# A change to a kernel

A Trainium2 kernel in raw Bass. Each change is traced through the code before it is run; then its result is given, and at the end why.

## The inputs

From the reference program:

~~~python
kernel_name = 'mk_perceiver_d1_seqx_r4_5b818a'
~~~

The reference program's inputs, by name, type and shape:

~~~text
x: float32 [2, 256, 256]
ctx_1024: float32 [2, 4096, 256]
L0_xattn_w_q: float32 [256, 1024]
L0_xattn_w_k: float32 [256, 1024]
L0_xattn_w_v: float32 [256, 1024]
L0_xattn_w_o: float32 [1024, 256]
L0_attn_wq: float32 [256, 256]
L0_attn_wk: float32 [256, 256]
L0_attn_wv: float32 [256, 256]
L0_attn_wo: float32 [256, 256]
L0_ffn_Wg: float32 [256, 8]
L0_ffn_bg: float32 [8]
L0_ffn_W1: float32 [8, 256, 256]
L0_ffn_b1: float32 [8, 256]
L0_ffn_W2: float32 [8, 256, 256]
L0_ffn_b2: float32 [8, 256]
~~~

## The kernel

This version passes the check below. Parts that the changes do not touch are left out, as marked.

~~~python
import math
from contextlib import ExitStack
import concourse.bass as bass
from concourse import mybir
FP32 = mybir.dt.float32
FP16 = mybir.dt.float16
BF16 = mybir.dt.bfloat16
ALU = mybir.AluOpType
ACT = mybir.ActivationFunctionType
AX = mybir.AxisListType
P = 128
B, TQ, TK, D = 2, 256, 4096, 256
T = B * TQ
NT = T // P
NC = D // P
XH, XD = 16, 64
HP = XH // 2
STEPS = HP * B
ORDER = tuple((i // 2, i % 2) for i in range(STEPS - 6)) + tuple(
# ... lines 20 to 22 left out
KCH = TK // 512
CS = 512 // P
# ... lines 25 to 36 left out
SCORE_BANKS = ((0, 1), (3, 4))
ACC = 2
FREE = 3
PK = 4
# ... lines 41 to 51 stand in the diff
OUT_AT, NORM_AT, OT_AT, Y_AT = 4, 5, 6, 9
BY_ACT = (0, 2, 3)
# ... lines 54 to 56 left out
VALUES_AT = {0: (1, (0,)), 1: (1, (1,)), 2: (2, (0, 1)), 3: (3, (0, 1)), 4: (4, (0, 1)), 6: (5, (0, 1)),
# ... lines 58 to 60 left out
UNIT_AT = {10 + u: u for u in range(16)}
# ... lines 62 to 75 left out
UNIT_BANKS = ((6, 3), (0, 2))
# ... lines 77 to 81 left out
AW = XD + 2
PSHIFT = 6.0 * math.log(2.0) / XSCALE
def perceiver(nc, x, ctx, wq, wk, wv, wo, aq, ak, av, ao, gw, gb, w1, b1, w2, b2, out):
    stack = ExitStack()
    def sb(name, shape, dt=FP32):
        return stack.enter_context(nc.sbuf_tensor(name, shape, dt))
    def sem(name):
        return stack.enter_context(nc.semaphore(name))
    with stack:
        ps = stack.enter_context(nc.psum_tensor("ps", [P, 8, 512], FP32))
        ctx_hi = sb("ctx_hi", [P, B, NC, TK], FP16)
        ctx_lo = sb("ctx_lo", [P, B, NC, TK], FP16)
        k_p = sb("k_p", [P, B, 2, TK], FP16)
        q_hi = sb("q_hi", [P, 3, TQ], FP16)
# ... lines 96 to 101 stand in the diff
        psums = sb("psums", [P, B, 2, 2, TQ])
        o_acc = sb("o_acc", [P, 2, 2, AW])
# ... lines 104 to 107 left out
        x_sb = sb("x_sb", [P, NT, D])
# ... lines 109 to 111 left out
        wk_hi = sb("wk_hi", [P, B, NC, P], FP16)
        wk_lo = sb("wk_lo", [P, B, NC, P], FP16)
# ... lines 114 to 119 left out
        ident = sb("ident", [P, P])
# ... lines 121 to 125 left out
        stage = (probs[:, :, :, :].rearrange("p (n a) h q -> p n (a h q)", n=2)
                 .rearrange("p n (t c) -> p n t c", c=D),
                 k_p[:, 1, :, :].rearrange("p i k -> p (i k)").bitcast(FP32)
                 .rearrange("p (n t c) -> p n t c", n=2, c=D))
        last_raw = sb("last_raw", [P, CS, D])
        raw1 = [m[:, 1, :, :].rearrange("p c k -> p (c k)").bitcast(FP32)
                .rearrange("p (c u d) -> p c u d", c=NC, d=D) for m in (ctx_hi, ctx_lo)]
        p_raw = probs[:, 0:NX, :, :]
        p_hi = probs[:, NX:NP, :, :].rearrange("p n h q -> p (n h q)").bitcast(FP16) \
# ... lines 135 to 141 stand in the diff
                      for m in (spare[:, 0:4096], hi32[:, 4096:8192]))
        w_raw = hi32[:, 0:4096]
        a_raw = lo32[:, 0:2048].rearrange("p (w t n) -> p w t n", w=4, t=NC)
        aqk_T = lo32[:, 2048:4096].rearrange("p (w c h d) -> p w c h d", w=2, c=NC, h=SH)
        avo_T = lo32[:, 0:1024].rearrange("p (w c n) -> p w c n", w=2, c=NC)
        k32 = k_p[:, :, :, :].rearrange("p b i k -> p (b i k)").bitcast(FP32)
        qkx = spare[:, 4096:8192].bitcast(FP16).rearrange("p (w i g t) -> p w i g t", w=2, i=2, g=4)
# ... lines 149 to 196 left out
        s_const = sem("s_const")
        s_x = sem("s_x")
        s_ctx = [sem(f"s_ctx{i}") for i in range(KCH)]
        s_raw = [sem(f"s_raw{i}") for i in range(KCH)]
        s_wqk = [sem("s_wqk0"), sem("s_wqk1")]
        s_wv = [sem("s_wv0"), sem("s_wv1")]
        s_wo = [sem("s_wo0"), sem("s_wo1")]
        s_ln = sem("s_ln")
# ... lines 205 to 216 stand in the diff
        s_wvl = sem("s_wvl")
        s_q = sem("s_q")
# ... lines 219 to 225 left out
        s_kh = sem("s_kh")
# ... lines 227 to 230 left out
        s_kl = sem("s_kl")
# ... lines 232 to 237 left out
        s_vl = sem("s_vl")
# ... lines 239 to 294 left out
        s_hm = sem("s_hm")
        s_dv = sem("s_dv")
# ... lines 297 to 312 stand in the diff
            return g // 4 * len(BY_ACT) + BY_ACT.index(g % 4) + 1
        def score_bank(n, pair, h):
# ... lines 315 to 317 left out
        def out_bank(n):
            return {STEPS - 2: FREE, STEPS - 3: SIDE}.get(n, PV)
# ... lines 320 to 332 left out
        def tail_sp(sp):
            sp.dma_start(gw_sb[:, :, :], gw.rearrange("(c p) e -> p c e", p=P)).then_inc(s_small, 16)
            sp.dma_start(gb_sb[:, :], gb.rearrange("(a e) -> a e", a=1)).then_inc(s_small, 16)
            sp.wait_ge(s_yx, STEPS)
            sp.dma_start(b1_raw[:, :], b1.rearrange("e (i p) -> (e i) p", p=P)).then_inc(s_small, 16)
            sp.dma_start(b2_sb[:, :], b2).then_inc(s_small, 16)
            for b in range(B):
                sp.wait_ge(s_x1, B + b + 1)
                sp.dma_start(out.rearrange("b (t p) c -> b p t c", p=P)[b, :, :, :],
                             x_sb[:, 2 * b:2 * b + 2, :]).then_inc(s_out, 16)
            sp.wait_ge(s_out, B * 16)
        def tail_constants(pool):
            for i, tile in enumerate((sel[:, :, :], sel_b[:, :, :], gather[:, :])):
                nc.gpsimd.memset(tile, 0.0).then_inc(s_tc, 1)
                pool.wait_ge(s_tc, i + 1)
            nc.gpsimd.memset(ones1[:, :], 1.0).then_inc(s_tc, 1)
            done = 4
            nc.gpsimd.memset(head_rows[:, :], 1.0).then_inc(s_tc, 1)
            for base, step, mult in ((0, -32, 1), (15, 32, -1)):
                done += 1
                pool.wait_ge(s_tc, done)
                nc.gpsimd.affine_select(out=head_rows[:, :], in_=head_rows[:, :],
                                        compare_op=ALU.is_ge, fill=0.0, base=base,
                                        pattern=[[step, 4]], channel_multiplier=mult) \
                    .then_inc(s_tc, 1)
            pool.wait_ge(s_tc, done + 1)
            for i, r in enumerate((16, 17)):
                nc.gpsimd.tensor_copy(sel[:, i, r:P:32], head_rows[:, :])
            nc.gpsimd.tensor_copy(gather[:, 112:128].rearrange("p (j r) -> p j r", r=4),
                                  head_rows[:, :].unsqueeze(2).to_broadcast([P, 4, 4]))
            nc.gpsimd.affine_select(out=sel_b[:, :, :], in_=sel_b[:, :, :], compare_op=ALU.not_equal,
                                    fill=1.0, base=0, pattern=[[-1, E], [0, P]],
                                    channel_multiplier=1).then_inc(s_tc, 1)
            pool.wait_ge(s_tc, done + 2)
            for e in range(E):
                i = nc.gpsimd.memset(rank[:, :, e], float(E - e))
            i.then_inc(s_tc, 1)
# ... lines 370 to 375 left out
        def place_product(pool, product):
            parts = ((0, 0), (0, 1), (1, 0), (0, 2), (1, 1), (2, 0))[product]
# ... lines 378 to 385 left out
        def tail_pool(pool):
# ... lines 387 to 395 left out
            for i in range(B * LAST):
                pool.wait_ge(s_hh, i + 1)
                nc.gpsimd.tensor_tensor(hid_p[:, i % 4, 1, :], hid_m[:, i % 4, :],
                                        hid_p[:, i % 4, 0, :], ALU.subtract).then_inc(s_hl, 1)
# ... lines 400 to 410 left out
        def take_turned(act, w):
            act.wait_ge(s_at, w + 1)
            if w < 2:
                if w == 0:
                    act.wait_ge(s_vone, 1)
                nc.scalar.activation(
                    aqk_T[:, w, :, :, 0:SD].rearrange("p c h d -> p (c h) d"),
                    ps[:, SIDE, :].rearrange("p (h d) -> p h d", d=SD),
                    ACT.Copy, scale=(1.0, -2.0)[w]).then_inc(s_ac, 1)
            else:
                nc.scalar.activation(avo_T[:, w - 2, :, :].rearrange("p c n -> p (c n)"),
                                     ps[:, SIDE, :], ACT.Copy).then_inc(s_ac, 1)
        def transposes_batch(pe, b):
            if b == 0:
                pe.wait_ge(s_vl, DONE0 * KCH + XT_IN + 1)
# ... lines 426 to 436 left out
        def qk(pe, i, b):
            w, g = divmod(i, 4)
            if b == 0:
                pe.wait_ge(s_vl, (DONE0 + 1) * KCH + i + 1)
# ... lines 441 to 495 left out
        def distances(pe, m, b, g, kt, jj):
# ... lines 497 to 503 left out
            keys = slice((2 * b + kt) * P, (2 * b + kt + 1) * P)
# ... lines 505 to 508 left out
            for i, (k_part, q_part) in enumerate(((0, 0), (0, 1), (1, 0))):
                for j in (2 * jj, 2 * jj + 1):
                    rows, bank = slice(32 * j, 32 * j + 32), UNIT_BANKS[b][jj] + j % 2
                    pe.matmul(ps[:, bank, 0:TQ], qkx[rows, 1, k_part, g, keys],
                              qkx[rows, 0, q_part, g, queries], start=(i == 0), stop=(i == 2))
            for j in (2 * jj, 2 * jj + 1):
                rows, bank = slice(32 * j, 32 * j + 32), UNIT_BANKS[b][jj] + j % 2
# ... lines 516 to 691 left out
        def expert_quarter(k):
            parts = (w1_p, w2_p)[k // 4]
# ... lines 694 to 696 left out
        def split_experts_high(act, k):
# ... lines 698 to 702 left out
            raw, high, _ = expert_quarter(k)
            nc.scalar.activation(high, raw, ACT.Copy, scale=ES).then_inc(s_eh, 1)
        def split_experts_low(dve, k):
            dve.wait_ge(s_eh, k + 1)
            raw, high, low = expert_quarter(k)
# ... lines 708 to 846 left out
        def row_vectors(dve):
# ... lines 848 to 863 left out
            sign, value, first, temp = (rvec[:, i:i + 1] for i in range(6, 10))
# ... lines 865 to 911 left out
        def ratios(dve, m, gg, b, kt, jj):
# ... lines 913 to 924 left out
            part = head_part(gg, kt, slice(2 * jj, 2 * jj + 2)).rearrange("p (h q) -> p h q", h=2)
            nc.vector.tensor_scalar(part, pair[:, :, 0:TQ], 0.0, None, ALU.max).then_inc(s_rt, 1)
            dve.wait_ge(s_rt, 2 * m + 1)
            nc.vector.scalar_tensor_tensor(part, pair[:, :, TQ:2 * TQ], 1e6, part,
                                           ALU.min, ALU.mult).then_inc(s_rt, 1)
        def tail_dve(dve, variance, normalised):
# ... lines 931 to 936 left out
            def take_turned(n, b, bank):
                dve.wait_ge(s_xt, NC + B + n)
                nc.vector.tensor_copy(xnT[:, :, b * TQ:(b + 1) * TQ],
                                      ps[:, bank, :].rearrange("p (c t) -> p c t", c=NC)).then_inc(s_xc, 1)
            def take_normalised(b):
                dve.wait_ge(s_xt, NC + B + 2 * b + 2)
# ... lines 943 to 947 left out
                nc.vector.tensor_tensor(xnT_p[:, 1, :, cols], turned, xnT_p[:, 0, :, cols],
                                        ALU.subtract).then_inc(s_xl, 1)
# ... lines 950 to 989 left out
            def shifted_logits(b):
                tiles = slice(2 * b, 2 * b + 2)
# ... lines 992 to 996 left out
            def first_best(b):
                tiles = slice(2 * b, 2 * b + 2)
# ... lines 999 to 1010 left out
            def masked(k):
# ... lines 1012 to 1016 left out
                nc.vector.tensor_tensor(hid_m[:, k % 4, :], hid[:, k % 4, :],
                                        ps[:, MASK_BANKS[k // NC % E], 0:TQ],
                                        ALU.mult).then_inc(s_hm, 1)
            def add_experts(b):
                dve.wait_ge(s_yo, LAST * (b + 1))
                nc.vector.scalar_tensor_tensor(
                    x_sb[:, 2 * b:2 * b + 2, :].rearrange("p t c -> p (t c)"), ps[:, SUM_BANKS[b], :],
                    1.0 / ES, x_sb[:, 2 * b:2 * b + 2, :].rearrange("p t c -> p (t c)"),
                    ALU.mult, ALU.add).then_inc(s_x1, 1)
# ... lines 1026 to 1048 left out
        def _(sp):
            wqk_cols = [w.rearrange("(c p) n -> p c n", p=P) for w in (wq, wk)]
            wv_cols = wv.rearrange("(c p) n -> p c n", p=P)
            def load_wqk(par, hp):
                for i, w in enumerate(wqk_cols):
                    sp.dma_start(wqk_raw[:, par, i, :, :], w[:, :, bass.ds(hp * P, P)]) \
                        .then_inc(s_wqk[par], 16)
            def load_wv(par, hp):
                sp.dma_start(wv_raw[:, par, :, :], wv_cols[:, :, bass.ds(hp * P, P)]) \
                    .then_inc(s_wv[par], 16)
            def load_wo(par, hp):
                sp.dma_start(wo_raw[:, par, :], wo[bass.ds(hp * P, P), :]).then_inc(s_wo[par], 16)
# ... lines 1061 to 1078 stand in the diff
            def step(n):
                par, (hp, b) = n % 2, ORDER[n]
                if n + 2 < STEPS:
                    sp.wait_ge(s_q, n + 1)
                    sp.wait_ge(s_wkl, n + 1)
                    load_wqk(par, ORDER[n + 2][0])
# ... lines 1085 to 1089 left out
                if n == DONE0:
                    sp.wait_ge(s_v, DONE0 * KCH)
                    for i, w in enumerate((aq, ak, av, ao)):
                        sp.dma_start(a_raw[:, i, :, :], w.rearrange("(t p) n -> p t n", p=P)) \
                            .then_inc(s_aw, 16)
                    load_experts(w1)
                if not more_after(n):
# ... lines 1097 to 1102 stand in the diff
        def _(pe):
            def transposes_x():
                pe.wait_ge(s_ln, LN)
                for c in range(NC):
                    for t in range(NT):
# ... lines 1108 to 1134 stand in the diff
                for c in range(NC):
                    mm = pe.matmul(ps[:, PV if n else MX, 0:TQ], wqk_raw[:, par, 0, c, :],
                                   xnT[:, c, b * TQ:(b + 1) * TQ],
                                   start=(c == 0), stop=(c == NC - 1))
                mm.then_inc(s_q, 1)
# ... lines 1140 to 1167 stand in the diff
                for t in [2 * half + i for half in halves for i in range(2)]:
                    toks = slice((CS * j + t) * P, (CS * j + t + 1) * P)
                    k = 0
                    for c in range(NC):
                        for y, w in ((ctx_hi, wv_hi), (ctx_hi, wv_lo), (ctx_lo, wv_hi)):
                            mm = pe.matmul(ps[:, bank, t * P:(t + 1) * P], y[:, b, c, toks],
                                           w[:, par, c, :], start=(k == 0), stop=(k == 5))
                            k += 1
                if 1 in halves:
                    mm.then_inc(s_v, 1)
            def maxima(u, n, par):
                j, t = divmod(u, 2)
                pe.wait_ge(s_kh, n * KCH + j + 1)
                if u == 0:
                    pe.wait_ge(s_qh, n + 1)
                if n:
                    pe.wait_ge(s_red, n * NU + u)
                else:
                    at_least(pe, s_red, u - 1)
                if (n, u) == (0, 0):
# ... lines 1188 to 1195 stand in the diff
                    pe.wait_ge(s_te, STEPS - 2)
                if n == STEPS - 1 and t == 0 and j == Y_IN + 1:
                    pe.wait_ge(s_ya, STEPS - 2)
                bank = MX if n or t == 0 else SCORE_BANKS[0][0]
                for h in range(2):
                    rows = slice(64 * h, 64 * h + 64)
                    mm = pe.matmul(ps[:, bank + 1 - h, :], q_hi[rows, n % 3, t * P:(t + 1) * P],
                                   k_p[rows, par, 0, 512 * j:512 * (j + 1)], start=True, stop=True)
                mm.then_inc(s_mx, 1)
# ... lines 1205 to 1209 left out
            def turn_output(n):
# ... lines 1211 to 1214 left out
                else:
                    pe.wait_ge(s_vl, min((n + 1) * KCH + OT_IN + 1, STEPS * KCH))
# ... lines 1217 to 1221 left out
            def project_o(n, par):
                if n == STEPS - 3:
                    pe.wait_ge(s_red, (STEPS - 1) * NU + 2 * Y_IN + 2)
                elif n < STEPS - 2:
                    pe.wait_ge(s_vl, (n + 1) * KCH + Y_IN + 1)
# ... lines 1227 to 1239 left out
            def scores(n, pair, par):
                for k in range(2):
                    s = 2 * pair + k
                    keys, cols = slice(s * P, (s + 1) * P), slice(k * TQ, (k + 1) * TQ)
                    for i, (k_part, q_part) in enumerate(((0, q_hi), (0, q_lo), (1, q_hi))):
                        for h in range(2):
                            rows = slice(64 * h, 64 * h + 64)
                            mm = pe.matmul(ps[:, score_bank(n, pair, h), cols], k_p[rows, par, k_part, keys],
                                           q_part[rows, n % 3, :], start=False, stop=(i == 2),
                                           skip_group_check=True)
                mm.then_inc(s_sc, 1)
            def scores_begin(n):
                pe.wait_ge(s_mr, n + 1)
                pe.wait_ge(s_kl, n * KCH + KCH)
                pe.wait_ge(s_ql, n + 1)
                if n == 0:
                    pe.wait_ge(s_kl, KCH + 1)
            def values_bank_free(n, q):
# ... lines 1258 to 1265 stand in the diff
                    pe.wait_ge(s_ya, n)
                if n + 2 < STEPS and q == Q_IN + 1:
# ... lines 1268 to 1274 left out
            def pv(g, s, n):
# ... lines 1276 to 1278 left out
                if s % CS == 0:
                    pe.wait_ge(s_vl, n * KCH + s // CS + 1)
                for h in range(2):
                    for t in range(2):
# ... lines 1283 to 1285 left out
                        pe.matmul(out, p_hi[:, s % NP, h, queries], value[:, XD:2 * XD + 1],
                                  start=(s == 0 and h == 0 and t == 0), stop=False,
                                  skip_group_check=True)
# ... lines 1289 to 1298 left out
            def step(n):
                par, b, first = n % 2, ORDER[n][1], n == 0
                for q in range(PERIODS):
# ... lines 1302 to 1311 left out
                    project_v(q, n, par, b, PV)
                    m, j = divmod((n + 1) * KCH + q + 1, KCH)
                    if m < STEPS:
                        pe.wait_ge(s_red, (n + 1) * NU + 2 * q + 2)
                        project_k(j, m, m % 2, ORDER[m][1], MX)
# ... lines 1317 to 1324 stand in the diff
                    if q == PERIODS - 1:
                        max_rows(n + 1)
                    if n == STEPS - 2 and q == OT_IN:
                        turn_output(n - 1)
# ... lines 1329 to 1336 stand in the diff
                        qk(pe, q, 0)
                    if q == Q_IN and n + 2 < STEPS:
                        project_q(n + 2, par, ORDER[n + 2][1])
# ... lines 1340 to 1346 left out
            def last_step(n):
                par, b = n % 2, ORDER[n][1]
                units = attn_units()
                def beside(s):
# ... lines 1351 to 1359 left out
                    if s in UNIT_AT:
                        m, gg, _, i, kt, jj = units[UNIT_AT[s]]
                        distances(pe, m, 0, i, kt, jj)
                for pair in range(PAIRS_A_STEP):
# ... lines 1364 to 1369 left out
                    q, half = divmod(pair, 2)
                    if pair in VALUES_AT:
                        j, parts = VALUES_AT[pair]
                        values_bank_free(n, j)
                        project_v(j, n, par, b, PV, parts)
# ... lines 1375 to 1402 stand in the diff
            for s in range(SLOTS - 4, SLOTS):
                pv((STEPS - 1) * SLOTS + s, s, STEPS - 1)
            tail_pe(pe, lambda: turn_output(STEPS - 1), lambda: project_o(STEPS - 1, 1))
        @block.scalar
        def _(act):
# ... lines 1408 to 1412 left out
            def split_v(n, par):
                act.wait_ge(s_wv[par], load_count(n, par, 16))
                at_least(act, s_v, (n - 1) * KCH)
                nc.scalar.activation(wv_hi[:, par, :, :], wv_raw[:, par, :, :], ACT.Copy,
                                     scale=WS).then_inc(s_wvh, 1)
            def take_q(n):
                act.wait_ge(s_q, n + 1)
                nc.scalar.activation(q_hi[:, n % 3, :], ps[:, PV if n else MX, 0:TQ], ACT.Copy) \
                    .then_inc(s_qh, 1)
            def take_k(j, n, par, bank):
                act.wait_ge(s_k, n * KCH + j + 1)
                nc.scalar.activation(k_p[:, par, 0, 512 * j:512 * (j + 1)], ps[:, bank, :], ACT.Copy) \
                    .then_inc(s_kh, 1)
            def take_v(j, n, bank):
                act.wait_ge(s_v, n * KCH + j + 1)
                at_least(act, s_pv, n * SLOTS + CS * (j - NV + 1))
                nc.scalar.activation(v_sb[:, j % NV, :, :, XD:2 * XD],
                                     ps[:, bank, :].rearrange("p (t h d) -> p t h d", t=CS, h=2),
                                     ACT.Copy).then_inc(s_vc, 1)
            def take_turned_output(n):
                act.wait_ge(s_tt, n + 1)
                at_least(act, s_yx, n)
                nc.scalar.activation(o_turn[:, :], ps[:, out_bank(n), 0:TQ], ACT.Copy).then_inc(s_te, 1)
            def take_max(n):
# ... lines 1437 to 1453 stand in the diff
                at_least(act, s_lo, 2 * done - NX + 2)
                for h in heads:
# ... lines 1456 to 1465 left out
            def step(n):
                par, first = n % 2, n == 0
                for q in range(PERIODS):
# ... lines 1469 to 1477 left out
                    take_v(q, n, PV)
                    high(n, s + 2)
                    m, j = divmod((n + 1) * KCH + q + 1, KCH)
                    if m < STEPS:
# ... lines 1482 to 1496 stand in the diff
                        take_q(n + 2)
                    if n == DONE0 and q == ROOT_IN:
# ... lines 1499 to 1506 left out
            def last_step(n):
# ... lines 1508 to 1514 left out
                for pair in range(PAIRS_A_STEP):
                    exponentials(n, pair, (0, 1))
                    beside(2 * pair)
                    q, half = divmod(pair, 2)
                    high(n, 2 * pair)
                    if pair in VALUES_AT and 1 in VALUES_AT[pair][1]:
                        take_v(VALUES_AT[pair][0], n, PV)
# ... lines 1522 to 1544 stand in the diff
            for n in range(STEPS - 1):
# ... lines 1546 to 1549 left out
        def _(dve):
# ... lines 1551 to 1553 left out
            def variance(i, tiles):
                for t in range(NT)[tiles]:
                    last = nc.vector.bn_stats(stats[:, t, :], x_sb[:, t, :])
                ln_link(last, LN * i + 1)
                for t in range(NT)[tiles]:
                    last = nc.vector.bn_aggr(mv[:, t, :], stats[:, t, :])
# ... lines 1560 to 1562 left out
            def normalised(i, tiles):
# ... lines 1564 to 1571 left out
                for t in range(NT)[tiles]:
                    last = nc.vector.tensor_scalar(xn[:, t, :], x_sb[:, t, :], mv[:, t, 0:1],
                                                   rstd[:, t:t + 1], ALU.subtract, ALU.mult)
                last.then_inc(s_ln, 1)
# ... lines 1576 to 1582 left out
            def split_k(n, par):
                dve.wait_ge(s_wkh, n + 1)
                low_part(wk_lo[:, par, :, :], wqk_raw[:, par, 1, :, :], wk_hi[:, par, :, :]) \
                    .then_inc(s_wkl, 1)
            def split_v(n, par):
                dve.wait_ge(s_wvh, n + 1)
                low_part(wv_lo[:, par, :, :], wv_raw[:, par, :, :], wv_hi[:, par, :, :]) \
                    .then_inc(s_wvl, 1)
            def take_q(n):
                dve.wait_ge(s_qh, n + 1)
                nc.vector.tensor_tensor(q_lo[:, n % 3, :], ps[:, PV if n else MX, 0:TQ], q_hi[:, n % 3, :],
                                        ALU.subtract).then_inc(s_ql, 1)
            def take_k(j, n, par, bank):
                keys = slice(512 * j, 512 * (j + 1))
                dve.wait_ge(s_kh, n * KCH + j + 1)
                nc.vector.tensor_tensor(k_p[:, par, 1, keys], ps[:, bank, :], k_p[:, par, 0, keys],
                                        ALU.subtract).then_inc(s_kl, 1)
            def maxima(u, n):
                j, t = divmod(u, 2)
                dve.wait_ge(s_mx, n * NU + u + 1)
                if u == 0:
                    at_least(dve, s_mn, n)
                bank = MX if n or t == 0 else SCORE_BANKS[0][0]
                nc.vector.tensor_reduce(m_part[:, j, t, :], ps[:, bank:bank + 2, :], AX.X, ALU.max) \
                    .then_inc(s_red, 1)
            def take_max(n):
                dve.wait_ge(s_red, n * NU + NU)
                at_least(dve, s_mt, n)
                for r in (0,):
# ... lines 1612 to 1622 stand in the diff
                nc.vector.tensor_tensor(chunk[:, :, :, 0:XD],
                                        ps[:, bank, :].rearrange("p (t h d) -> p t h d", t=CS, h=2),
                                        chunk[:, :, :, XD:2 * XD], ALU.subtract).then_inc(s_vl, 1)
            def split_p(g, s):
                dve.wait_ge(s_exp, 2 * (g // 2) + 2)
                at_least(dve, s_pv, g - NP + 1)
# ... lines 1629 to 1631 left out
            def take_output(n, g):
                dve.wait_ge(s_pv, g + 1)
                at_least(dve, s_on, n)
                nc.vector.tensor_copy(o_acc[:, :, :, :].rearrange("p h t n -> p (h t n)"),
                                      ps[:, ACC, 0:4 * AW]).then_inc(s_or, 1)
# ... lines 1637 to 1652 left out
            def step(n):
                par, first = n % 2, n == 0
                for q in range(PERIODS):
# ... lines 1656 to 1664 left out
                    if q == SPLIT_V_IN:
                        split_v(n + 1, 1 - par)
                    if q == SPLIT_K_IN and n + 2 < STEPS:
                        split_k(n + 2, par)
                    take_v(q, n, PV)
                    m, j = divmod((n + 1) * KCH + q + 1, KCH)
                    if m < STEPS:
# ... lines 1672 to 1680 stand in the diff
                        add_output(n - 1, ORDER[n - 1][1])
                    if q == Q_IN and n + 2 < STEPS:
                        take_q(n + 2)
                    if first and q == Q_IN:
                        dve.wait_ge(s_const, 4)
# ... lines 1686 to 1693 left out
            def last_step(n):
                units = attn_units()
                def beside(s):
# ... lines 1697 to 1710 left out
                    if s in UNIT_AT:
                        m, gg, _, i, kt, jj = units[UNIT_AT[s]]
                        ratios(dve, m, gg, 0, kt, jj)
                for pair in range(PAIRS_A_STEP):
                    beside(2 * pair)
                    q, half = divmod(pair, 2)
                    if half == 0:
                        split_p(n * SLOTS + 2 * pair + 1, 2 * pair + 1)
                    if pair in VALUES_AT and 1 in VALUES_AT[pair][1]:
                        take_v(VALUES_AT[pair][0], n, PV)
                    beside(2 * pair + 1)
            nc.vector.memset(m_neg[:, :, :], 0.0).then_inc(s_mz, 1)
            dve.wait_ge(s_mz, 1)
            nc.vector.memset(m_neg[:, :, 1:P:64], PSHIFT).then_inc(s_mz, 1)
            dve.wait_ge(s_mz, 2)
            dve.wait_ge(s_x, 16)
# ... lines 1727 to 1747 stand in the diff
                step(n)
# ... lines 1749 to 1755 left out
        def _(pool):
            nc.gpsimd.memset(ident[:, :], 0.0).then_inc(s_const, 1)
            nc.gpsimd.memset(v_sb[:, :, :, :, 2 * XD:OW], WS).then_inc(s_const, 1)
            pool.wait_ge(s_const, 2)
            nc.gpsimd.affine_select(out=ident[:, :], in_=ident[:, :], compare_op=ALU.not_equal,
# ... lines 1761 to 1778 stand in the diff
                        else:
# ... lines 1780 to 1787 left out
                    nc.gpsimd.tensor_tensor(p_lo[:, s % NP, :, :].rearrange("p h q -> p (h q)"),
                                            p_raw[:, s % NX, :, :].rearrange("p h q -> p (h q)"),
                                            p_hi[:, s % NP, :, :].rearrange("p h q -> p (h q)"),
                                            ALU.subtract).then_inc(s_lo, 1)
# ... lines 1792 to 1813 left out
~~~

## The check

Each version is built for the chip and then run in the instruction-level simulator with its race detector on. The run must end, and the outputs must be finite and agree with the reference within bounds. A version can fail by a data race, a semaphore race, a deadlock, NaN or inf, wrong values, a read of memory that it has not written, or a refusal by the build. The simulator fills memory that was never written with NaN and refuses most reads of bytes that still belong to an earlier tile. The race detector takes semaphore waits and drains, with what follows from them, as order. Queue order serves between TensorE's matmuls and transposes, except in the row-tile case below; on another engine it does not order a compute instruction's write after an earlier compute instruction's read, whatever the distance. It also counts as data races, when nothing orders them, two engines on one PSUM bank and 32-partition quadrant, reads included; two matmuls from different row tiles of one tiling mode into one bank and quadrant; and two Pool instructions in which different Q7 cores both read or both write the same 16 partitions, the cores being counted from each operand's start partition. A wait on an engine's compute instruction covers its earlier compute instructions. Most reads of SBUF or PSUM bytes last written under another tensor's name are refused, padding included.

## Change 1, to the kernel above

~~~diff
--- before.py
+++ after.py
@@ -41,11 +41,12 @@
 PV = 5
 MX = 6
 SIDE = 7
-TURNED = 2
-EARLY = 2
 PERIODS = SLOTS // 4
 PAIRS_A_STEP = SLOTS // 2
-LATER_AT = {q: q + EARLY for q in range(KCH - EARLY)}
+EARLY = 2
+SPLIT_AT = {q: q + EARLY for q in range(KCH - EARLY)}
+NAT = 8
+LEAD = 4
 OT_IN, Y_IN, SPLIT_V_IN, SPLIT_K_IN, Q_IN = 1, 2, 3, 4, 6
 TURN_IN = {3: 0, 4: 1, 5: 2, 6: 3}
 VARIANCE_IN, ROOT_IN, NORMALISED_IN, XT_IN = 3, 4, 5, 7
@@ -96,6 +97,7 @@
         q_lo = sb("q_lo", [P, 3, TQ], FP16)
         m_row = sb("m_row", [P, B, TQ], FP16)
         level = sb("level", [P, P], FP16)
+        minus = sb("minus", [P, P], FP16)
         spare = sb("spare", [P, TK * 2])
         v_sb = sb("v_sb", [P, NV, CS, 2, OW], FP16)
         probs = sb("probs", [P, NP, 2, TQ])
@@ -135,7 +137,7 @@
             .rearrange("p (n h q) -> p n h q", n=NP, h=2)
         p_lo = psums[:, :, :, :, :].rearrange("p b k h q -> p (b k h q)").bitcast(FP16) \
             .rearrange("p (n h q) -> p n h q", n=NP, h=2)
-        copies = psums[:, :, :, :, :].rearrange("p b k h q -> p b k (h q)")
+        nat = spare[:, :].bitcast(FP16).rearrange("p (n i w) -> p n i w", n=NAT, i=2)
         hi32 = ctx_hi[:, :, :, :].rearrange("p b c k -> p (b c k)").bitcast(FP32)
         lo32 = ctx_lo[:, :, :, :].rearrange("p b c k -> p (b c k)").bitcast(FP32)
         w1_p, w2_p = (m.bitcast(FP16).rearrange("p (i e c n) -> p i e c n", i=2, e=E, c=NC)
@@ -205,12 +207,11 @@
         s_sd = sem("s_sd")
         s_xt = sem("s_xt")
         s_xc = sem("s_xc")
-        s_tp = sem("s_tp")
         s_th = sem("s_th")
         s_tl = sem("s_tl")
-        s_cx = sem("s_cx")
-        s_ch = sem("s_ch")
-        s_cl = sem("s_cl")
+        s_dh = [sem(f"s_dh{i}") for i in range(NAT)]
+        s_dl = [sem(f"s_dl{i}") for i in range(NAT)]
+        s_kn = sem("s_kn")
         s_wkh = sem("s_wkh")
         s_wkl = sem("s_wkl")
         s_wvh = sem("s_wvh")
@@ -297,16 +298,36 @@
         def at_least(eng, semaphore, count):
             if not (isinstance(count, int) and count <= 0):
                 eng.wait_ge(semaphore, count)
-        def context_part(i):
+        def raw_parts(i):
             b, u = divmod(i, KCH)
-            return b, u, slice(512 * u, 512 * (u + 1))
-        def raw_tile(b, u, t):
             if b == 0:
                 n = u // 2
-                return stage[n // 2][:, n % 2, 4 * (u % 2) + t, :]
-            if u == KCH - 1:
-                return last_raw[:, t, :]
-            return raw1[t // 2][:, t % 2, u + 1, :]
+                parts = [(stage[n // 2][:, n % 2, 4 * (u % 2):4 * (u % 2) + 4, :], slice(0, CS))]
+            elif u == KCH - 1:
+                parts = [(last_raw[:, :, :], slice(0, CS))]
+            else:
+                parts = [(raw1[m][:, :, u + 1, :], slice(2 * m, 2 * m + 2)) for m in range(2)]
+            return [(raw.rearrange("p t (c k) -> p t c k", c=NC), tiles) for raw, tiles in parts]
+        def nat_part(i, low, tiles):
+            return nat[:, i % NAT, low, :].rearrange("p (c t k) -> p t c k", c=NC, t=CS)[:, tiles, :, :]
+        def split_context_high(act, i):
+            b, u = divmod(i, KCH)
+            if b == 0:
+                act.wait_ge(s_ctx[u], 16)
+            else:
+                act.wait_ge(s_raw[u], 32)
+            if i >= NAT:
+                act.wait_ge(s_dh[i % NAT], 16)
+            for raw, tiles in raw_parts(i):
+                last = nc.scalar.activation(nat_part(i, 0, tiles), raw, ACT.Copy)
+            last.then_inc(s_th, 1)
+        def split_context_low(pool, i):
+            pool.wait_ge(s_th, i + 1)
+            if i >= NAT:
+                pool.wait_ge(s_dl[i % NAT], 16)
+            for raw, tiles in raw_parts(i):
+                last = nc.gpsimd.tensor_tensor(nat_part(i, 1, tiles), raw, nat_part(i, 0, tiles), ALU.subtract)
+            last.then_inc(s_tl, 1)
         def load_count(n, par, each):
             return (n - par) * (each // 2) + each
         def high_by_act(g):
@@ -1061,18 +1082,35 @@
             sp.dma_start(x_sb[:, :, :], x.rearrange("b (t p) c -> p (b t) c", p=P)).then_inc(s_x, 16)
             chunks = ctx.rearrange("b (n p t) c -> b n p t c", p=P, t=8)
             load_wqk(0, 0)
-            for u in range(KCH):
-                tiles = slice(4 * (u % 2), 4 * (u % 2) + 4)
-                sp.dma_start(stage[u // 4][:, u // 2 % 2, tiles, :], chunks[0, u // 2, :, tiles, :]) \
-                    .then_inc(s_ctx[u], 16)
-                if u == 2:
-                    load_wv(0, 0)
-                    load_wqk(1, 0)
-            for u in range(KCH):
+            load_wv(0, 0)
+            load_wqk(1, 0)
+            def load_context(u):
                 for i in range(2):
                     to = last_raw[:, 2 * i:2 * i + 2, :] if u == KCH - 1 else raw1[i][:, :, u + 1, :]
                     first = 4 * (u % 2) + 2 * i
                     sp.dma_start(to, chunks[1, u // 2, :, first:first + 2, :]).then_inc(s_raw[u], 16)
+            def turn_context(i, low):
+                b, u = divmod(i, KCH)
+                if low:
+                    sp.wait_ge(s_tl, i + 1)
+                else:
+                    sp.wait_ge(s_th, i + 1)
+                    if b == 1 and u >= 1:
+                        sp.wait_ge(s_tl, i)
+                sp.dma_start((ctx_hi, ctx_lo)[low][:, b, :, 512 * u:512 * (u + 1)],
+                             nat[:, i % NAT, low, :], transpose=True).then_inc((s_dh, s_dl)[low][i % NAT], 16)
+            turn_context(0, 0)
+            for u in range(1, KCH + 1):
+                if u < KCH:
+                    turn_context(u, 0)
+                turn_context(u - 1, 1)
+                if u - 1 in (3, 5):
+                    load_context((u - 4) // 2)
+            for u in range(2, KCH):
+                load_context(u)
+                if u in (3, 5):
+                    turn_context(KCH + u // 4, 0)
+                    turn_context(KCH + u // 4, 1)
             def load_experts(w):
                 sp.dma_start(w_raw.rearrange("p (m n) -> p m n", n=F),
                              w.rearrange("e (c p) n -> p (e c) n", p=P)).then_inc(s_ew, 16)
@@ -1097,6 +1135,10 @@
                     sp.wait_ge(s_el, 4)
                     load_experts(w2)
             for n in range(STEPS):
+                if n == 2:
+                    for u in range(EARLY, KCH):
+                        turn_context(KCH + u, 0)
+                        turn_context(KCH + u, 1)
                 step(n)
             tail_sp(sp)
         @block.tensor
@@ -1108,27 +1150,6 @@
                         mm = pe.transpose(ps[:, MX + c, t * P:(t + 1) * P],
                                           xn[:, t, c * P:(c + 1) * P], ident[:, :])
                     mm.then_inc(s_xt, 1)
-            def turn_context(b, u, c, bank):
-                for t in range(CS):
-                    mm = pe.transpose(ps[:, bank, t * P:(t + 1) * P],
-                                      raw_tile(b, u, t)[:, c * P:(c + 1) * P], ident[:, :])
-                return mm
-            def transposes_ctx(i):
-                b, u, _ = context_part(i)
-                if b == 0:
-                    pe.wait_ge(s_ctx[u], 16)
-                else:
-                    pe.wait_ge(s_raw[u], 32)
-                at_least(pe, s_th, i)
-                for c in range(NC):
-                    mm = turn_context(b, u, c, TURNED + c)
-                mm.then_inc(s_tp, 1)
-            def transposes_later(q, u, c):
-                if c == 0:
-                    pe.wait_ge(s_raw[u], 32)
-                else:
-                    pe.wait_ge(s_vl, q + 1)
-                turn_context(1, u, c, (SIDE, PV)[c]).then_inc(s_cx, 1)
             def project_q(n, par, b):
                 at_least(pe, s_vl, (n - 2) * KCH + Q_IN + 1)
                 pe.wait_ge(s_wqk[par], load_count(n, par, 32))
@@ -1140,28 +1161,36 @@
             def project_k(j, n, par, b, bank):
                 if j == 0:
                     pe.wait_ge(s_wkl, n + 1)
-                if n == 1 and j >= EARLY:
-                    pe.wait_ge(s_cl, 2 * (j - EARLY) + 2)
+                if n == 1:
+                    pe.wait_ge(s_dh[j], 32)
+                    pe.wait_ge(s_dl[j], 32)
                 keys = slice(512 * j, 512 * (j + 1))
                 for c in range(NC):
                     for i, (w, y) in enumerate(((wk_hi, ctx_hi), (wk_hi, ctx_lo), (wk_lo, ctx_hi))):
                         mm = pe.matmul(ps[:, bank, :], w[:, par, c, :], y[:, b, c, keys],
                                        start=(c == 0 and i == 0), stop=(c == 1 and i == 2))
                 mm.then_inc(s_k, 1)
-            def project_first_k(j, bank):
-                if j == 0:
-                    pe.wait_ge(s_wkl, 1)
-                keys = slice(512 * j, 512 * (j + 1))
-                products = [(w, y, c) for w, y in ((wk_hi, ctx_hi), (wk_lo, ctx_hi), (wk_hi, ctx_lo))
-                            for c in range(NC)]
-                for i, (w, y, c) in enumerate(products):
-                    if i == 0:
-                        pe.wait_ge(s_th, j + 1)
-                    if i == 4:
-                        pe.wait_ge(s_tl, j + 1)
-                    mm = pe.matmul(ps[:, bank, :], w[:, 0, c, :], y[:, 0, c, keys],
-                                   start=(i == 0), stop=(i == 5))
+            def project_first_k(j, part):
+                keys, bank = slice(512 * j, 512 * (j + 1)), (PV, PK)[j % 2]
+                if part == 0:
+                    at_least(pe, s_kl, j - 1)
+                    if j == 0:
+                        pe.wait_ge(s_wkl, 1)
+                    pe.wait_ge(s_dh[j], 16)
+                    for w in (wk_hi, wk_lo):
+                        for c in range(NC):
+                            pe.matmul(ps[:, bank, :], w[:, 0, c, :], ctx_hi[:, 0, c, keys],
+                                      start=(w is wk_hi and c == 0), stop=False)
+                    return
+                pe.wait_ge(s_dl[j], 16)
+                for c in range(NC):
+                    mm = pe.matmul(ps[:, bank, :], wk_hi[:, 0, c, :], ctx_lo[:, 0, c, keys],
+                                   start=False, stop=(c == NC - 1))
                 mm.then_inc(s_k, 1)
+            def subtract_high(j):
+                pe.wait_ge(s_kh, j + 1)
+                pe.matmul(ps[:, (PV, PK)[j % 2], :], minus[:, :], k_p[:, 0, 0, 512 * j:512 * (j + 1)],
+                          start=False, stop=True, skip_group_check=True).then_inc(s_kn, 1)
             def project_v(j, n, par, b, bank, halves=(0, 1)):
                 if j == 0 and 0 in halves:
                     pe.wait_ge(s_wvl, n + 1)
@@ -1188,8 +1217,6 @@
                     pe.wait_ge(s_ql, 1)
                 if n and t == 0:
                     pe.wait_ge(s_kl, n * KCH + j + 1)
-                if n == 1 and t == 0:
-                    at_least(pe, s_cl, min(2 * j - 1, NC * len(LATER_AT)))
                 if n == DONE0 + 1 and t == 0 and j - 1 in TURN_IN:
                     pe.wait_ge(s_ac, TURN_IN[j - 1] + 1)
                 if n == STEPS - 1 and t == 0 and j == OT_IN + 1:
@@ -1258,8 +1285,6 @@
                 at_least(pe, s_vl, n * KCH + q)
                 if (n, q) == (0, 0):
                     pe.wait_ge(s_ql, 2)
-                if n == 0 and q - 1 in LATER_AT:
-                    pe.wait_ge(s_cl, 2 * q)
                 if 1 <= n < STEPS - 2 and q == OT_IN + 1:
                     pe.wait_ge(s_te, n)
                 if 1 <= n < STEPS - 2 and q == Y_IN + 1:
@@ -1317,8 +1342,6 @@
                     else:
                         pe.wait_ge(s_red, (n + 1) * NU + 2 * q + 2)
                         project_v(0, n + 1, 1 - par, ORDER[n + 1][1], MX)
-                    if first and q in LATER_AT:
-                        transposes_later(q, LATER_AT[q], 0)
                     if n == DONE0 and q in TURN_IN:
                         pe.wait_ge(s_red, (n + 1) * NU + 2 * q + 2)
                         turn_weights(pe, TURN_IN[q])
@@ -1329,8 +1352,6 @@
                     if n == STEPS - 2 and q == Y_IN:
                         project_o(n - 1, 1 - par)
                     pv_before(n, q, (0, 1))
-                    if first and q in LATER_AT:
-                        transposes_later(q, LATER_AT[q], 1)
                     if q == Y_IN and 0 < n < STEPS - 2:
                         project_o(n - 1, 1 - par)
                     if n == DONE0 + 1:
@@ -1375,28 +1396,24 @@
                     pv_before(n, q, (2 * half, 2 * half + 1))
                     beside(2 * pair + 1)
             pe.wait_ge(s_const, 3)
-            transposes_ctx(0)
             transposes_x()
-            project_first_k(0, PV)
-            transposes_ctx(1)
+            project_first_k(0, 0)
             pe.wait_ge(s_xc, NC)
             project_q(0, 0, 0)
-            for j in range(2, KCH + 2):
-                transposes_ctx(j)
-                if j < KCH + 1:
-                    at_least(pe, s_kl, j - 2)
-                    project_first_k(j - 1, (PV, PK)[(j - 1) % 2])
-                else:
-                    pe.wait_ge(s_kl, KCH - 1)
-                    project_q(1, 1, 1)
-                maxima(2 * (j - 2), 0, 0)
-                maxima(2 * (j - 2) + 1, 0, 0)
+            project_first_k(0, 1)
+            pe.wait_ge(s_const, 5)
+            for j in range(KCH):
+                if j + 1 < KCH:
+                    for part in range(2):
+                        project_first_k(j + 1, part)
+                subtract_high(j)
+                maxima(2 * j, 0, 0)
+                maxima(2 * j + 1, 0, 0)
+            pe.wait_ge(s_kl, KCH - 1)
+            project_q(1, 1, 1)
             pe.wait_ge(s_kl, KCH)
-            pe.wait_ge(s_tl, KCH + 1)
             project_k(0, 1, 1, 1, PK)
             max_rows(0)
-            pe.wait_ge(s_tl, KCH + EARLY)
-            pe.wait_ge(s_const, 4)
             for n in range(STEPS - 1):
                 step(n)
             last_step(STEPS - 1)
@@ -1437,17 +1454,10 @@
                 act.wait_ge(s_mt, n + 1)
                 nc.scalar.activation(m_row[:, n % 2, :], ps[:, SIDE, 0:TQ], ACT.Copy, scale=1.0 / MS) \
                     .then_inc(s_mr, 1)
-            def context(i):
-                b, _, keys = context_part(i)
-                act.wait_ge(s_tp, i + 1)
-                nc.scalar.activation(ctx_hi[:, b, :, keys], ps[:, TURNED:TURNED + 2, :], ACT.Copy)
-                at_least(act, s_tl, i - 1)
-                nc.scalar.activation(copies[:, i % 2, :, :], ps[:, TURNED:TURNED + 2, :], ACT.Copy) \
-                    .then_inc(s_th, 1)
-            def context_later(u, c):
-                act.wait_ge(s_cx, NC * (u - EARLY) + c + 1)
-                nc.scalar.activation(ctx_hi[:, 1, c, 512 * u:512 * (u + 1)], ps[:, (SIDE, PV)[c], :],
-                                     ACT.Copy).then_inc(s_ch, 1)
+            def take_low_k(j):
+                act.wait_ge(s_kn, j + 1)
+                nc.scalar.activation(k_p[:, 0, 1, 512 * j:512 * (j + 1)], ps[:, (PV, PK)[j % 2], :], ACT.Copy) \
+                    .then_inc(s_kl, 1)
             def exponentials(n, pair, heads):
                 done = n * PAIRS_A_STEP + pair
                 act.wait_ge(s_sc, done + 1)
@@ -1482,15 +1492,13 @@
                         take_k(j, m, m % 2, MX)
                     else:
                         take_v(0, n + 1, MX)
-                    if first and q in LATER_AT:
-                        context_later(LATER_AT[q], 0)
                     if n == DONE0 and q in TURN_IN:
                         take_turned(act, TURN_IN[q])
                     if q == PERIODS - 1:
                         take_max(n + 1)
                     high(n, s + 3)
-                    if first and q in LATER_AT:
-                        context_later(LATER_AT[q], 1)
+                    if first and q in SPLIT_AT:
+                        split_context_high(act, KCH + SPLIT_AT[q])
                     if q == OT_IN and not first:
                         take_turned_output(n - 1)
                     if q == Q_IN and n + 2 < STEPS:
@@ -1522,23 +1530,34 @@
                     if half == 1:
                         high(n, 2 * pair + 1)
                     beside(2 * pair + 1)
+            chunks = ctx.rearrange("b (n p t) c -> b n p t c", p=P, t=8)
+            for u in range(KCH):
+                tiles = slice(4 * (u % 2), 4 * (u % 2) + 4)
+                act.dma_start(stage[u // 4][:, u // 2 % 2, tiles, :], chunks[0, u // 2, :, tiles, :]) \
+                    .then_inc(s_ctx[u], 16)
             root_of_variance(act, 0, slice(0, NT))
             split_k(0, 0)
-            context(0)
+            split_context_high(act, 0)
+            split_context_high(act, 1)
             act.wait_ge(s_xt, NC)
             for c in range(NC):
                 nc.scalar.activation(xnT[:, c, :], ps[:, MX + c, :], ACT.Copy).then_inc(s_xc, 1)
-            take_k(0, 0, 0, PV)
-            context(1)
+            split_context_high(act, 2)
             take_q(0)
-            for j in range(2, KCH + 2):
-                context(j)
+            split_context_high(act, 3)
+            for j in range(KCH):
+                take_k(j, 0, 0, (PV, PK)[j % 2])
+                if j >= 1:
+                    take_low_k(j - 1)
+                if j + LEAD < KCH:
+                    split_context_high(act, j + LEAD)
+                if j == 3:
+                    split_v(0, 0)
                 if j == 4:
-                    split_v(0, 0)
-                if j == 5:
                     split_k(1, 1)
-                if j < KCH + 1:
-                    take_k(j - 1, 0, 0, (PV, PK)[(j - 1) % 2])
+                if j in (5, 6):
+                    split_context_high(act, KCH + j - 5)
+            take_low_k(KCH - 1)
             take_q(1)
             take_k(0, 1, 1, PK)
             take_max(0)
@@ -1612,11 +1631,6 @@
                     i = nc.vector.tensor_reduce(m_neg[:, :, r:P:64], m_part[:, :, :, :].rearrange(
                         "p j t h -> p t h j"), AX.X, ALU.max, negate=True)
                 i.then_inc(s_mn, 1)
-            def context_later(u, c):
-                keys = slice(512 * u, 512 * (u + 1))
-                dve.wait_ge(s_ch, NC * (u - EARLY) + c + 1)
-                nc.vector.tensor_tensor(ctx_lo[:, 1, c, keys], ps[:, (SIDE, PV)[c], :],
-                                        ctx_hi[:, 1, c, keys], ALU.subtract).then_inc(s_cl, 1)
             def take_v(j, n, bank):
                 dve.wait_ge(s_vc, n * KCH + j + 1)
                 chunk = v_sb[:, j % NV, :, :, :]
@@ -1672,9 +1686,6 @@
                         take_k(j, m, m % 2, MX)
                     else:
                         take_v(0, n + 1, MX)
-                    if first and q in LATER_AT:
-                        context_later(LATER_AT[q], 0)
-                        context_later(LATER_AT[q], 1)
                     if q == 0 and not first:
                         take_output(n - 1, n * SLOTS - 1)
                     if q == Y_IN and not first:
@@ -1727,21 +1738,15 @@
             variance(0, slice(0, NT))
             split_k(0, 0)
             normalised(0, slice(0, NT))
-            for j in range(1, KCH + 2):
-                if j >= 2:
-                    maxima(2 * (j - 2), 0)
-                if j == 5:
+            take_q(0)
+            for j in range(KCH):
+                maxima(2 * j, 0)
+                if j == 3:
                     split_v(0, 0)
-                if j == 6:
+                if j == 4:
                     split_k(1, 1)
-                if j < KCH + 1:
-                    take_k(j - 1, 0, 0, (PV, PK)[(j - 1) % 2])
-                if j == 1:
-                    take_q(0)
-                if j == KCH + 1:
-                    take_q(1)
-                if j >= 2:
-                    maxima(2 * (j - 2) + 1, 0)
+                maxima(2 * j + 1, 0)
+            take_q(1)
             take_max(0)
             take_k(0, 1, 1, PK)
             for n in range(STEPS - 1):
@@ -1761,18 +1766,18 @@
                                     fill=1.0, base=0, pattern=[[-1, P]], channel_multiplier=1) \
                 .then_inc(s_const, 1)
             nc.gpsimd.memset(level[:, :], MS).then_inc(s_const, 1)
+            pool.wait_ge(s_const, 4)
+            nc.gpsimd.tensor_scalar(minus[:, :], ident[:, :], -1.0, None, ALU.mult).then_inc(s_const, 1)
+            tail_constants(pool)
             for i in range(KCH + EARLY):
-                b, _, keys = context_part(i)
-                pool.wait_ge(s_th, i + 1)
-                nc.gpsimd.tensor_tensor(ctx_lo[:, b, :, keys], copies[:, i % 2, :, :],
-                                        ctx_hi[:, b, :, keys], ALU.subtract).then_inc(s_tl, 1)
-            pool.wait_ge(s_tl, KCH + EARLY)
-            tail_constants(pool)
+                split_context_low(pool, i)
             def step(n):
                 for s in range(SLOTS):
                     g = n * SLOTS + s
                     if n == DONE0 and s == ZERO_AT:
                         zero_rows(pool)
+                    if n == 0 and s % 4 == 2 and s // 4 in SPLIT_AT:
+                        split_context_low(pool, KCH + SPLIT_AT[s // 4])
                     if n == DONE0 - 1 and s in PLACE_AT:
                         if PLACE_AT[s] is None:
                             nc.gpsimd.memset(place[:, :, :, :], 0.0).then_inc(s_tc, 1)
~~~

### Trace

1. Hunks in order.
- Constants: TURNED and LATER_AT go; SPLIT_AT={0:2,…,5:7}, NAT=8 and LEAD=4 arrive.
- New SBUF tile `minus`; `copies` (psums) gives way to `nat`, a view of `spare`.
- s_tp, s_cx, s_ch, s_cl go; s_dh[8], s_dl[8], s_kn arrive.
- Helpers: raw_parts, nat_part, split_context_high (ACT), split_context_low (Pool).
- SP: the b=0 context loads leave; turn_context DMA transposes arrive, with chunks 10..15 before step(2).
- PE: context transposes go; project_k and project_first_k get DMA waits; subtract_high is added; s_cl waits go.
- ACT: b=0 loads, splits, and take_low_k, which increments s_kl.
- DVE: context_later and the take_k of the prologue loop go.
- Pool: `minus`, tail_constants moved up, splits in the prologue and in step 0.

2. Views. `spare` holds 8192 fp32 = 16384 fp16 = 8 slots × 2 × 1024. nat_part reads w as (c t k) = 2·4·128 = 1024. Raw is [P,t,256], split as c,k. Operands are [P,4,2,128], or [P,2,2,128] for b=1 except chunk 15, and the shapes agree. Pool reads SBUF only. For chunk 5, n=2 gives stage[1][:,0,4:8], and the DMA writes stage[1][:, 2%2, 4:8]: the same place.

3. Is the transpose legal? It is issued from SP (HWDGE), with 2-byte data, 128 partitions and an SBUF destination, as the Trainium skill's DMA page asks. The source is [128,1024] and the destination [128,2,512], which has to mean out[k,c,128t+p]=in[p,c,t,k]. Whether the builder accepts that grouping the Trainium skill does not say, and it stays as residual risk. Every transpose is on SP, so the two-stream corruption does not arise; the ACT DMAs are plain copies.

4. Does a turned chunk destroy raw data? Raw chunk u of b=1 sits in slot u+1 of ctx_hi and ctx_lo, while turned chunk u writes slot u, which is raw u-1. The high turn waits s_th≥i+1 and, for u≥1, s_tl≥i, so both engines have read raw i-1. The low turn waits s_tl≥i+1, which follows s_th≥i+1. Chunk 15 uses last_raw, and its destination slot 7 holds raw 14, consumed by the same rule. The line `sp.wait_ge(s_tl, i)` settles this.

5. Does nat slot reuse race? Besides s_raw[u]≥32, ACT's high write for i≥8 waits only s_dh[i%8]≥16, and the DMA is not the only reader: Pool reads nat high i-8. For i=8, ACT is at j=5 after take_k(5), s_k≥6. PE gave that after s_dl[5]≥16, whose DMA followed s_tl≥6, so Pool has finished lows 0..5. For i=9, lows 0..6 are done; in step 0 PE has waited s_dl[7], so all eight are. Pool's low write waits s_dl[i%8]≥16, its only previous reader.

6. Prologue liveness. The SP order is h0, h1, l0, h2, l1, h3, l2, h4, l3…
- PE's first part needs h0, then s_xc. ACT splits 0 and 1, copies xnT, splits 2, takes q, splits 3. l0 needs s_th≥2, which is available.
- PE j=0: fk(1) needs l1, behind h2 (s_th≥3). Subtract(0) needs s_kh≥1.
- ACT j=0: take_k(0), split 4. ACT j=1: take_k(1) needs s_k≥2, given before subtract(0); then take_low_k(0) meets s_kn≥1.
- PE j=1: fk(2) wants s_kl≥1, given there.
- PE j=4: fk(5) needs l5, behind h6 (s_th≥7), split at ACT j=2. PE j=6: fk(7) needs l7, s_tl≥8, from split 7 at ACT j=3.
- SP then loads raw; load_context(0) and (1) were issued already, so ACT's splits 8 and 9 at j=5 and 6 find s_raw at 32. The turns of 8 and 9 follow.
No cycle appears.

7. Is PSUM sound? fk(j) starts its bank with start=True and later products accumulate. take_k reads it, then subtract_high waits `s_kh, j + 1` and adds -1·high with start=False, in a bank where has_written is set and nothing intervenes. take_low_k waits s_kn. fk(j+2) waits s_kl≥j+1, so the bank is free. project_q(1) into PV waits s_kl≥7, and chunk 6 was the last one in PV; project_k(0,1) into PK waits 8. Maxima use banks 6,7 and 0,1, disjoint from 4 and 5. The values are product minus rounded high, the same low part as before.

8. s_kl now has two incrementing engines. Can a wait be met by the wrong one? DVE's ninth follows s_kh≥9, which follows project_k(0,1), which follows PE's `wait_ge(s_kl, KCH)`. That is ordered. The second DMA on s_dh[i] starts only after ACT saw 16, and likewise for s_dl through Pool, so ≥16 and ≥32 keep single meanings.

9. Are stage bytes overwritten early? take_k(0,1) writes k_p[:,1], the b=0 raw of chunks 4..7. project_k with n==1 waits s_dl[0]≥32: that DMA followed s_tl≥9, hence all b=0 reads by Pool and ACT. Writes to probs follow as well, ACT's own write after read included.

10. Step 0, period by period. At q=0 PE projects j=1 (chunk 9, turned in the prologue). At q=1 it needs chunk 10: ACT splits it at q=0, Pool before slot 2's low part. At q=6 it needs chunk 15, split at q=5. ACT's `s_lo, 2 * done - NX + 2`, with done=2q+1 and NX=4 by the view sizes, asks 4q; Pool has 4q+2 when it stops for ACT. No circular wait in that reading. Lines 1469 to 1477 are left out.

11. Does SP reach chunk 10's turn in time? `if n == 2` comes after step(0) and step(1). Printed waits in those are s_q≥1,2 and s_wkl≥1,2, all met in the prologue. step(2) would wait s_q≥3, from step 0 q=6, so before it is the latest workable place. Lines 1085 to 1089 are left out; the prologue loads only wv parity 0, which suggests that step(n) loads wv for n+1. A wait there on progress inside step 0 beyond q=1 would hang, but nothing printed shows one.

12. Constants. Pool's s_const goes 1..5, `minus` waits 4, and PE waits 5 before subtract_high. The later level users are covered. tail_constants moves earlier; the backing of sel and rank is left out. `minus` grows a partition by 256 bytes. Semaphores rise by 13, with 256 on the core. The s_cl waits removed from maxima and values_bank_free guarded SIDE and PV against transposes that no longer exist. Late users of `spare` (expert halves, qkx) come around DONE0, long after PE's waits for 32.

13. Weighing: no certain fault emerges. The riskiest new access is ACT's overwrite of nat high while Pool may read it, closed through `pe.wait_ge(s_dl[j], 16)` and take_k's s_k wait. What remains is the transpose's destination shape and SP's unseen waits. The forecast is a pass.

Verdict before the run: it passes the check (chance of passing: 75 in 100).

### Result

The version was refused by the build.

~~~text
AssertionError: DMA transpose output [[16384, 128], [4096, 2], [1, 512]] ([step, size] per dimension) must address, in order, exactly what the instruction writes: on each of 128 partitions, 8 run(s) of 128 consecutive elements, one per 128 source columns. Each run starts 4096 elements after the one before: the output's middle step rounded toward 0 to a multiple of 16, or 0 with no middle dimension or one of size 1. A contiguous [128, 8, 128] output always matches.
  line 1816, in kernel: perceiver(nc, *args)
  line 1069, in perceiver: @block.sync
  line 1102, in _: turn_context(0, 0)
  line 1100, in turn_context: sp.dma_start((ctx_hi, ctx_lo)[low][:, b, :, 512 * u:512 * (u + 1)],
~~~

## Trying a fix

Step 3 left the destination grouping open, and the build settles it. The change's `turn_context` gives one transpose 1024 source columns of `nat`, so each partition gets 8 runs of 128, spaced by a single middle step. Its destination `[:, b, :, 512 * u:512 * (u + 1)]` has steps [4096, 2] and [1, 512]: the needed runs start 128 apart inside each c and jump 4096 between c, which no single step describes. A repair has to give each transpose equally spaced runs. Splitting by c does so: 512 columns into [128, 4, 128] with middle step 128, leaving the layout of `ctx_hi` and `ctx_lo` to its readers. Both transposes increment the slot's semaphore by 16, so every wait on `s_dh` and `s_dl` must double: 16 to 32, and 32 to 64.

~~~diff
--- before.py
+++ after.py
@@ -318,5 +318,5 @@
                 act.wait_ge(s_raw[u], 32)
             if i >= NAT:
-                act.wait_ge(s_dh[i % NAT], 16)
+                act.wait_ge(s_dh[i % NAT], 32)
             for raw, tiles in raw_parts(i):
                 last = nc.scalar.activation(nat_part(i, 0, tiles), raw, ACT.Copy)
@@ -325,5 +325,5 @@
             pool.wait_ge(s_th, i + 1)
             if i >= NAT:
-                pool.wait_ge(s_dl[i % NAT], 16)
+                pool.wait_ge(s_dl[i % NAT], 32)
             for raw, tiles in raw_parts(i):
                 last = nc.gpsimd.tensor_tensor(nat_part(i, 1, tiles), raw, nat_part(i, 0, tiles), ALU.subtract)
@@ -1098,6 +1098,9 @@
                     if b == 1 and u >= 1:
                         sp.wait_ge(s_tl, i)
-                sp.dma_start((ctx_hi, ctx_lo)[low][:, b, :, 512 * u:512 * (u + 1)],
-                             nat[:, i % NAT, low, :], transpose=True).then_inc((s_dh, s_dl)[low][i % NAT], 16)
+                for c in range(NC):
+                    to = (ctx_hi, ctx_lo)[low][:, b, c, 512 * u:512 * (u + 1)]
+                    sp.dma_start(to.rearrange("p (t k) -> p t k", k=P),
+                                 nat[:, i % NAT, low, 512 * c:512 * (c + 1)],
+                                 transpose=True).then_inc((s_dh, s_dl)[low][i % NAT], 16)
             turn_context(0, 0)
             for u in range(1, KCH + 1):
@@ -1163,6 +1166,6 @@
                     pe.wait_ge(s_wkl, n + 1)
                 if n == 1:
-                    pe.wait_ge(s_dh[j], 32)
-                    pe.wait_ge(s_dl[j], 32)
+                    pe.wait_ge(s_dh[j], 64)
+                    pe.wait_ge(s_dl[j], 64)
                 keys = slice(512 * j, 512 * (j + 1))
                 for c in range(NC):
@@ -1177,5 +1180,5 @@
                     if j == 0:
                         pe.wait_ge(s_wkl, 1)
-                    pe.wait_ge(s_dh[j], 16)
+                    pe.wait_ge(s_dh[j], 32)
                     for w in (wk_hi, wk_lo):
                         for c in range(NC):
@@ -1183,5 +1186,5 @@
                                       start=(w is wk_hi and c == 0), stop=False)
                     return
-                pe.wait_ge(s_dl[j], 16)
+                pe.wait_ge(s_dl[j], 32)
                 for c in range(NC):
                     mm = pe.matmul(ps[:, bank, :], wk_hi[:, 0, c, :], ctx_lo[:, 0, c, keys],
~~~

Each destination is now four runs of 128, 128 elements apart, which matches four groups of 128 source columns. Each slot's first use ends at 32 and its second at 64, and the second starts only after ACT or Pool saw 32, so the counts stay unambiguous. The queue carries twice as many transposes, all from SP. Unseen waits before `if n == 2` and the access order on `nat` and the raw chunks were never run and could hide a second fault. A pass is the likelier outcome. Chance of passing: 66 in 100.

The patched version read memory that it had not written, or went out of bounds.

~~~text
RuntimeError: Attempt to read data for psum tensor ps (id: 1) accessed memory that's partially uninitialized
~~~

### A second try, on top of the first

The run shows the first fault gone: the kernel builds, and another fault that it hid now shows. The message names `ps` but no line. Before the change, `turn_context(b, u, c, TURNED + c)` wrote banks 2 and 3 in full. The change removes those transposes, and the new prologue uses only banks 0, 1 and 4 to 7. `take_output` copies `ps[:, ACC, 0:4 * AW]`, 264 columns of bank 2 with AW = 66, while the printed product of `pv` is XD + 1 = 65 columns wide. So likely one padding column per head and half, formerly left by a transpose, is now unwritten. A repair can supply initial data for banks 2 and 3. Narrowing the copy would leave `o_acc` padding unwritten for left-out readers, so an early memset is safer.

~~~diff
--- before.py
+++ after.py
@@ -1734,4 +1734,5 @@
                         take_v(VALUES_AT[pair][0], n, PV)
                     beside(2 * pair + 1)
+            nc.vector.memset(ps[:, ACC:ACC + 2, :], 0.0)
             nc.vector.memset(m_neg[:, :, :], 0.0).then_inc(s_mz, 1)
             dve.wait_ge(s_mz, 1)
~~~

The memset is DVE's first instruction, fp32 over banks 2 and 3. PE waits `s_ln` in `transposes_x` before any matmul, and that wait covers earlier DVE work, so no race or bank collision with PE arises. The written-bits stay untouched, and the first `pv` product uses start=True. Padding columns then hold finite zeros. Risks are a different uninitialised read, left-out code that seeds bank 3, or a race later in the run; a pass is somewhat likelier than not. Chance of passing: 68 in 100.

The patched version passed the check.

The run confirms the patch as a whole, in the simulator and not on a chip. It cures both faults and gives up only the single transpose per chunk and half. Two readings rest on left-out lines: the padding column on the slice behind `out` in `pv`, and "uses only banks 0, 1 and 4 to 7" on `max_rows`, whose body is not printed. The version before the change passed with transposed context in the columns that only its transposes had written, so the zeros matter as written data and not for their value. Whether any left-out reader of `o_acc` uses the padding is not printed, so the run does not show that it could reach an output.

## Why change 1 failed

The build's message gives the deciding rule: a DMA transpose spaces its 128-element runs by one constant step, the destination's middle step rounded toward 0 to a multiple of 16, and the destination must address exactly those places in order. Before the change `pe.transpose` turned the context in PSUM, and engine copies placed it in any layout. The second rule is that a read needs every PSUM column in its range written. The removed transposes had met that by filling the bank that later became `ACC`.

On a chip. The build refuses this version, so no program exists and nothing reaches a chip.

The trace in hindsight. Step 3 went wrong. It wrote that the destination "has to mean out[k,c,128t+p]", then left acceptance as "residual risk". The steps were never computed, although the spacing between the c halves and between tiles is in the printed shapes, and one middle step cannot give both. The exact rule appears only in the message, but the irregular run starts were visible.

Step 12 and the bank check in step 7 missed the second fault, which the first try's run brought out as an uninitialised read of `ps`. `TURNED = 2` and `ACC = 2` name the same bank, and the range that `take_output` reads could have been set against what `pv` writes. The run named no line, but the patched version, which adds only the memset to the first try, passed.

Step 13 named ACT's overwrite of nat high as the riskiest access, and no run reported a fault there. It did list the destination shape as what remained, yet still forecast a pass.

To carry over. When a DMA transpose replaces another path, write out the destination's [step, size] list and compare the start of every 128-element run with one constant middle step, rounded toward 0 to a multiple of 16. For removed PSUM writers, check whether a later read covers columns that only they had written.
